# A change to a kernel

A Trainium2 kernel in Tile for eight cores. Each change is traced through the code before it is run; then its result is given, and at the end why.

## The inputs

From the reference program:

~~~python
kernel_name = 'mk_decoder_postln_d1_seqx_r4_5496be'
~~~

The reference program's inputs, by name, type and shape, before any split over the cores:

~~~text
x: bfloat16 [8, 112, 512]
ctx_1024: bfloat16 [8, 375, 256]
L0_attn_wq: bfloat16 [512, 512]
L0_attn_wk: bfloat16 [512, 512]
L0_attn_wv: bfloat16 [512, 512]
L0_attn_wo: bfloat16 [512, 512]
L0_xattn_Wq: bfloat16 [512, 2048]
L0_xattn_Wk: bfloat16 [256, 2048]
L0_xattn_Wv: bfloat16 [256, 2048]
L0_xattn_Wo: bfloat16 [2048, 512]
L0_xattn_gq: bfloat16 [128]
L0_xattn_gk: bfloat16 [128]
L0_ffn_gate_w: bfloat16 [8, 512]
L0_ffn_gate_bias: bfloat16 [8]
L0_ffn_shared_gw: bfloat16 [1408, 512]
L0_ffn_shared_dw: bfloat16 [512, 704]
L0_ffn_up_w: bfloat16 [8, 704, 512]
L0_ffn_down_w: bfloat16 [8, 512, 352]
~~~

## The kernel

This version passes the check below.

~~~python
from contextlib import ExitStack
import concourse.bass as bass
import concourse.tile as tile
from concourse import mybir
from concourse.replica_groups import get_cc_xor_peer_info, get_hbm_peer
F32 = mybir.dt.float32
BF = mybir.dt.bfloat16
U32 = mybir.dt.uint32
ALU = mybir.AluOpType
ACTF = mybir.ActivationFunctionType
AX = mybir.AxisListType
ENG = mybir.EngineType
T = 112
D = 512
H = 16
HD = 32
XD = 128
KV = 375
CD = 256
E_ = 8
EH = 4
HID = 352
HS = 704
KT = [(0, 128), (128, 128), (256, 119)]
NEG = -1.0e30
VG = (0, 1, 2)
NG = (0,)
MESH = ("core_a", "core_b", "hbm")
class Plan:
    LAG = {"PE": 0.2, "ACT": 0.13, "DVE": 0.13, "POOL": 0.2, "DMA": 0.0}
    def __init__(self, caps):
        self.caps, self.steps, self.writers, self.users = caps, [], {}, {}
        self.late = 0.0
    def loaded(self, token, t):
        self.step({"DMA": t}, None, w=(token,))
    def step(self, eng, fn, r=(), w=(), take=(), use=(), spare=0):
        i = len(self.steps)
        deps = {d for tok in r for d in self.writers[tok]}
        for tok in w:
            self.writers.setdefault(tok, []).append(i)
        for b in (*take, *use):
            self.users.setdefault(b, set()).add(i)
        self.steps.append((eng, fn, deps, take, (*take, *use), spare, self.late))
    def emit(self, order, idle_fn):
        engines = {"P": "PE", "A": "ACT", "D": "DVE", "V": "POOL"}
        words = order.split()
        todo = {i for i, (eng, *_) in enumerate(self.steps) if "DMA" not in eng}
        assert sorted(int(w[1:]) for w in words if w != "-") == sorted(todo)
        for w in words:
            if w == "-":
                idle_fn()
            else:
                self.steps[int(w[1:])][1](engines[w[0]])
ORDER = """
P17 P61 D18 P19 P23 P21 D20 D24 D22 P76 P80 D77 P92 A81 P68 A78 D93 P96 A69 D82 P72 D94 A97 P25 A70 D73 D98 A74 P84
D26 P71 P88 A85 P75 P27 D86 A89 D90 P79 P83 P87 A28 P91 P95 P99 P292 P29 A100 D293 P30 P34 P32 D31 P38 D35 A40 D33 P36
P101 D39 A43 P41 D102 D37 V103 A46 P44 D42 - D45 P52 - V104 P53 A49 P47 P119 D48 P111 D120 V106 P50 A112 P107 D121 A51
P54 P152 D108 V105 A113 P55 D109 A153 P127 D56 P123 A128 D58 P135 A124 P57 P115 D129 A125 D136 P59 P146 D60 P110 D116
P114 A147 P62 D137 D117 P162 D63 P154 A163 P131 A64 D155 P150 A132 D65 P118 P122 A151 P160 D133 P66 A161 P126 P158 D67
P165 A159 P257 A166 A167 P168 P130 D259 P134 P138 A169 P172 P170 A139 P195 D173 D171 A258 P140 A196 D174 P260 P178
D141 A197 P156 D179 V144 A261 P198 P200 D157 A175 P180 P264 P262 D181 A199 P271 V145 P148 A176 D265 P207 A149 D182
P202 D263 V143 A184 D177 P226 A183 D266 V142 D203 A267 D185 P269 A227 - - D272 - A268 P186 P229 D270 - A187 - P190
D201 A230 P188 - D273 A228 D191 P209 - D189 P164 A274 D210 P233 P192 A275 D204 D208 P238 A205 D234 P231 P240 A193 D232
P277 P279 A206 D276 P281 D211 D235 P194 D278 A236 D280 D282 A213 D241 P283 A212 D239 P285 D284 A237 P215 D242 D214
D286 P219 A244 P222 P217 D220 A243 P287 D216 D218 P288 A223 D245 P246 D289 P248 A247 P250 D249 P221 A251 D290 P253
D224 P252 A254 P225 D255 P256 P291
"""
def input_shard_spec():
    return {
        "x": (MESH, None, None),
        "ctx_1024": (MESH, None, None),
        "L0_ffn_up_w": ("hbm", None, None),
        "L0_ffn_down_w": ("hbm", None, None),
    }
def kernel(tc, ins, outs):
    nc = tc.nc
    ins = {k: v[tuple(slice(None) for _ in v.shape)] for k, v in ins.items()}
    outs = [o[tuple(slice(None) for _ in o.shape)] for o in outs]
    x_d = ins["x"][0]
    ctx_d = ins["ctx_1024"][0]
    out_d = outs[0]
    with (
        tc.sbuf_pool(name="const", bufs=1) as cp,
        tc.sbuf_pool(name="wts", bufs=1) as wp,
        tc.sbuf_pool(name="act", bufs=1) as ap,
        tc.sbuf_pool(name="work", bufs=2) as kp,
        tc.psum_pool(name="ps", bufs=1) as pp,
        tc.manual_schedule(engines={ENG.PE, ENG.Activation, ENG.DVE, ENG.SP}),
        ExitStack() as stack,
    ):
        def bank(tag, bufs):
            def alloc(shape, dt=F32):
                return pp.tile(shape, dt, tag=tag, bufs=bufs, name="ps_" + tag)
            return alloc
        sc = mm = ac = py = bank("ps", 8)
        mmul = nc.tensor.matmul
        dve, act = nc.vector, nc.scalar
        act.preload_act_table_set("natural_log_exp_and_others")
        load = nc.sync.dma_start
        x_sb = ap.tile([T, D], BF, name="x_sb", tag="x_sb")
        load(out=x_sb[:], in_=x_d)
        ctx_sb = ap.tile([128, 3, CD], BF, name="ctx_sb")
        load(out=ctx_sb[:, 0:2, :], in_=ctx_d[0:256, :].rearrange("(t p) c -> p t c", p=128))
        load(out=ctx_sb[0:119, 2, :], in_=ctx_d[256:375, :])
        w_attn = wp.tile([128, 4, 4, D], BF, name="w_attn", tag="w_attn")
        wT = {n: w_attn[:, i] for i, n in enumerate(("wq", "wk", "wv", "wo"))}
        Wk = wp.tile([128, 2, 2048], BF, name="Wk")
        Wv = wp.tile([128, 2, 2048], BF, name="Wv")
        Wq = wp.tile([128, 4, 2048], BF, name="Wq", tag="Wq")
        big = {"Wk": Wk, "Wv": Wv, "Wq": Wq}
        for n in ("Wk0", "wq", "wk", "wv", "Wq0", "Wk1", "Wv0", "wo", "Wv1", "Wq1", "Wo"):
            if n == "Wo":
                Wo = wp.tile([128, 16, D], BF, name="Wo", tag="w_attn")
                load(out=Wo[:], in_=ins["L0_xattn_Wo"].rearrange("(c p) n -> p c n", p=128))
            elif n in wT:
                load(out=wT[n], in_=ins["L0_attn_" + n], transpose=True)
            else:
                cols = slice(1024 * int(n[2]), 1024 * int(n[2]) + 1024)
                load(out=big[n[:2]][:, :, cols], in_=ins["L0_xattn_" + n[:2]][:, cols].rearrange("(c p) n -> p c n", p=128))
        gwT = wp.tile([128, 4, 2 * HS], BF, name="gwT")
        load(out=gwT[:], in_=ins["L0_ffn_shared_gw"], transpose=True)
        dwT = wp.tile([128, 6, D], BF, name="dwT")
        dw = ins["L0_ffn_shared_dw"]
        load(out=dwT[:, 0:5, :], in_=dw[:, 0:640], transpose=True)
        load(out=dwT[:, 5:6, :], in_=dw[:, 576:704], transpose=True)
        upT = []
        dnT = wp.tile([128, 3, EH * D], BF, name="dnT")
        dsrc = ins["L0_ffn_down_w"].rearrange("e c h -> (e c) h")
        for i in range(2):
            u = wp.tile([128, 4, 2 * HS], BF, name=f"upT{i}", tag="Wq" if i else "upT0")
            load(out=u[:], in_=ins["L0_ffn_up_w"][2 * i:2 * i + 2].rearrange("e h c -> (e h) c"), transpose=True)
            upT += [u[:, :, 0:HS], u[:, :, HS:2 * HS]]
            if i == 0:
                load(out=dnT[:, 0:2, :], in_=dsrc[:, 0:256], transpose=True)
                load(out=dnT[:, 2:3, :], in_=dsrc[:, 224:352], transpose=True)
        warm = cp.tile([128, 512], BF, name="warm")
        dve.memset(warm[:], 0.0)
        ident = cp.tile([128, 128], BF, name="ident")
        dve.memset(ident[:], 0.0)
        nc.gpsimd.affine_select(
            out=ident[:], in_=ident[:], compare_op=ALU.not_equal, fill=1.0, base=0,
            pattern=[[-1, 128]], channel_multiplier=1,
        )
        mq = cp.tile([T, 4, T], BF, name="mq")
        dve.memset(mq[:], 0.0)
        nc.gpsimd.affine_select(
            out=mq[:], in_=mq[:], compare_op=ALU.is_ge, fill=NEG, base=32,
            pattern=[[0, 4], [-1, T]], channel_multiplier=1,
        )
        eps = cp.tile([128, 2], F32, name="eps")
        dve.memset(eps[:, 0:1], 1e-5)
        dve.memset(eps[:, 1:2], 128e-5)
        ones = cp.tile([128, 128], BF, name="ones")
        dve.memset(ones[:], 1.0)
        nm1 = ap.tile([T, H], F32, name="nm1")
        rk = ap.tile([128, 2, 3, 2, 128], BF, name="rk")
        dve.memset(rk[:], 0.0)
        v1 = ap.tile([T, H, HD + 1], BF, name="v1", tag="v1")
        nc.gpsimd.memset(v1[:, :, HD:HD + 1], 1.0)
        gq = cp.tile([128, 1], BF, name="gq")
        gk = cp.tile([128, 1], BF, name="gk")
        nc.gpsimd.dma_start(out=gq[:], in_=ins["L0_xattn_gq"].unsqueeze(1))
        nc.gpsimd.dma_start(out=gk[:], in_=ins["L0_xattn_gk"].unsqueeze(1))
        gate_sb = cp.tile([E_, D], BF, name="gate_sb")
        nc.gpsimd.dma_start(out=gate_sb[:], in_=ins["L0_ffn_gate_w"])
        gbias = cp.tile([T, E_], BF, name="gbias")
        nc.gpsimd.dma_start(out=gbias[:], in_=ins["L0_ffn_gate_bias"].partition_broadcast(T))
        iota8 = cp.tile([T, E_], F32, name="iota8")
        nc.gpsimd.iota(iota8[:], pattern=[[1, E_]], base=0, channel_multiplier=0,
                       allow_small_or_imprecise_dtypes=True)
        g2 = cp.tile([128, 1], F32, name="g2")
        nc.gpsimd.tensor_tensor(out=g2[:], in0=gq[:], in1=gk[:], op=ALU.mult)
        libw = cp.tile([128, 8], BF, name="libw")
        nc.gpsimd.partition_broadcast(libw[:], warm[0:1, 0:8])
        my_e = (dve.partition_id() & 1) * EH
        def keep_warm(p, n):
            for _ in range(n):
                mmul(p[:], warm[:, 0:128], warm[:], start=True, stop=True, skip_group_check=True)
        keep_warm(mm([128, 512]), 8)
        def transposes(p, src, rows, chunks):
            for c in chunks:
                nc.tensor.transpose(p[:, c, :], src[0:rows, c * 128:(c + 1) * 128], ident[0:rows, 0:rows])
        def ln_stats(r):
            st = kp.tile([T, 6], F32, name="st")
            mv = kp.tile([T, 2], F32, name="mv")
            dve.bn_stats(out=st[:], in_=r[:])
            dve.bn_aggr(out=mv[:], in_=st[:])
            return mv
        def ln_rstd(mv):
            rstd = kp.tile([T, 1], F32, name="rstd")
            act.activation(out=rstd[:], in_=mv[:, 1:2], func=ACTF.Ln, bias=eps[0:T, 0:1])
            act.activation(out=rstd[:], in_=rstd[:], func=ACTF.Exp, scale=-0.5)
            return rstd
        def ln_out(o, r, mv, rstd):
            dve.tensor_scalar(out=o, in0=r[:], scalar1=mv[:, 0:1], scalar2=rstd[:], op0=ALU.subtract, op1=ALU.mult)
        def ln_centred(o, r, mv):
            c = ap.tile([T, D], BF, name="centred", tag="v1")
            dve.tensor_scalar(out=c[:], in0=r[:], scalar1=mv[:, 0:1], scalar2=None, op0=ALU.subtract)
            rstd = ln_rstd(mv)
            dve.tensor_scalar(out=o[:], in0=c[:], scalar1=rstd[:], scalar2=None, op0=ALU.mult)
        plan = Plan({"ps": 7, "sq": 6, "sn": 6, "Pn": 3, "PT": 2, "PC": 2, "sqq": 2, "lr": 2})
        for token, at in (
            ("ident", 3.0), ("mq", 3.4), ("gate", 10.0), ("x", 2.9), ("ctx", 3.4), ("wq", 5.4), ("wk", 7.5), ("wv", 9.6),
            ("Wk0", 11.3), ("Wk1", 12.9), ("wo", 14.7), ("Wv0", 16.3), ("Wv1", 17.9), ("Wq0", 21.1), ("Wq1", 24.3), ("Wo", 30.7), ("g2", 8.0),
        ):
            plan.loaded(token, at)
        t_ = {}
        def ps(key):
            return ("ps", key)
        def pe(us, fn, **k):
            plan.step({"PE": us}, lambda e: fn(), **k)
        def on_dve(us, fn, **k):
            plan.step({"DVE": us}, lambda e: fn(), **k)
        def on_act(us, fn, **k):
            plan.step({"ACT": us}, lambda e: fn(), **k)
        def copy(a_us, d_us, out, in_, **k):
            plan.step({"ACT": a_us, "DVE": d_us},
                      lambda e: (act.copy if e == "ACT" else dve.tensor_copy)(out=out(), in_=in_()), **k)
        def new(key, shape, dt=F32):
            t_[key] = mm(shape, dt)
            return t_[key]
        def tile_(name, shape, dt=BF):
            return ap.tile(shape, dt, name=name, tag=name)
        xT = tile_("xT", [128, 4, T])
        pe(0.25, lambda: transposes(new("xT", [128, 4, T], BF), x_sb, T, range(4)), r=("x", "ident"), w=("xT_p",), take=(ps("xT"),))
        on_dve(0.3, lambda: dve.tensor_copy(out=xT[:], in_=t_["xT"][:]), r=("xT_p",), w=("xT",), use=(ps("xT"),))
        ctxT = tile_("ctxT", [128, 2, 384])
        def ctx_T(t, k0, n):
            p = new(f"ctxT{t}", [128, 2, 128], BF)
            for c in range(2):
                nc.tensor.transpose(p[:, c, 0:n], ctx_sb[0:n, t, c * 128:(c + 1) * 128], ident[0:n, 0:n])
        for t, (k0, n) in enumerate(KT):
            pe(0.12, lambda t=t, k0=k0, n=n: ctx_T(t, k0, n), r=("ctx", "ident"), w=(f"ctxT_p{t}",), take=(ps(f"ctxT{t}"),))
            on_dve(0.2, lambda t=t, k0=k0, n=n: dve.tensor_copy(out=ctxT[:, :, k0:k0 + n], in_=t_[f"ctxT{t}"][:, :, 0:n]),
                   r=(f"ctxT_p{t}",), w=("ctxT",), use=(ps(f"ctxT{t}"),))
        qT = tile_("qT", [128, 4, T])
        kT = tile_("kT", [128, 4, T])
        def proj(key, w):
            p = new(key, [128, 4, T])
            for m in range(4):
                for c in range(4):
                    mmul(p[:, m, :], w[:, c, m * 128:(m + 1) * 128], xT[:, c, :], start=(c == 0), stop=(c == 3))
        pe(0.85, lambda: proj("q", wT["wq"]), r=("xT", "wq"), w=("q_p",), take=(ps("q"),))
        on_dve(0.53, lambda: dve.tensor_scalar(out=qT[:], in0=t_["q"][:], scalar1=HD ** -0.5, scalar2=None, op0=ALU.mult),
               r=("q_p",), w=("qT",), use=(ps("q"),))
        pe(0.85, lambda: proj("k", wT["wk"]), r=("xT", "wk"), w=("k_p",), take=(ps("k"),))
        copy(0.42, 0.53, lambda: kT[:], lambda: t_["k"][:], r=("k_p",), w=("kT",), use=(ps("k"),))
        def heads1(key, l, r_, cs, is_):
            for c in cs:
                for i in is_:
                    r = slice(32 * i, 32 * i + 32)
                    mmul(t_[f"{key}{i}"][:, c, :], l[r, c, :], r_[r, c, :], start=(c == 0), stop=False, skip_group_check=True)
        def all_heads():
            for i in range(4):
                new(f"S{i}", [T, 4, T])
            heads1("S", qT, kT, range(4), range(4))
        def shut_q(i):
            mmul(t_[f"S{i}"][:, :, 33:T], ident[0:T, 0:T], mq[:, :, 33:T], start=False, stop=True, skip_group_check=True)
        pe(0.3, all_heads, r=("qT", "kT"), w=("S",), take=tuple(ps(f"S{i}") for i in range(4)))
        for i in range(4):
            pe(0.2, lambda i=i: shut_q(i), r=("S", "mq"), w=(f"Sm{i}",), use=(ps(f"S{i}"),))
            on_dve(0.53, lambda i=i: dve.tensor_reduce(out=nm1[:, 4 * i:4 * i + 4], in_=t_[f"S{i}"][:], axis=AX.X, op=ALU.max, negate=True),
                   r=(f"Sm{i}",), w=(f"nm1{i}",), use=(ps(f"S{i}"),))
        def v_proj():
            p = new("v", [T, D])
            for c in range(4):
                mmul(p[:], xT[:, c, :], wT["wv"][:, c, :], start=(c == 0), stop=(c == 3))
        pe(1.05, v_proj, r=("xT", "wv"), w=("v_p",), take=(ps("v"),))
        copy(0.48, 0.6, lambda: v1[:, :, 0:HD], lambda: t_["v"][:].rearrange("p (h d) -> p h d", h=H), r=("v_p",), w=("v1",), use=(ps("v"),))
        P1 = tile_("P1", [T, 4, 4, T])
        P1T = tile_("P1T", [T, 4, 4, T])
        def numer1(i):
            for c in range(4):
                act.activation(out=P1[:, i, c, :], in_=t_[f"S{i}"][:, c, :], func=ACTF.Exp, bias=nm1[:, 4 * i + c:4 * i + c + 1])
        def p1_T(i):
            p = new(f"PT1{i}", [T, 4, T], BF)
            for c in range(4):
                nc.tensor.transpose(p[:, c, :], P1[:, i, c, :], ident[0:T, 0:T])
        for i in range(4):
            on_act(1.1, lambda i=i: numer1(i), r=(f"nm1{i}",), w=(f"P1n{i}",), use=(ps(f"S{i}"),))
            pe(0.24, lambda i=i: p1_T(i), r=(f"P1n{i}", "ident"), w=(f"P1p{i}",), take=(ps(f"PT1{i}"),))
            copy(0.42, 0.3, lambda i=i: P1T[:, i], lambda i=i: t_[f"PT1{i}"][:], r=(f"P1p{i}",), w=(f"P1{i}",), use=(ps(f"PT1{i}"),))
        o1 = tile_("o1", [T, D])
        o1v = o1[:].rearrange("p (h d) -> p h d", h=H)
        o1T = tile_("o1T", [128, 4, T])
        pv_seen = set()
        def pv1(i):
            if not pv_seen:
                new("po0", [T, 8, HD + 1])
                new("po1", [T, 8, HD + 1])
            for c in range(4):
                h = 4 * c + i
                mmul(t_[f"po{c // 2}"][:, h % 8, :], P1T[:, i, c, :], v1[:, h, :], start=(not pv_seen and c % 2 == 0), stop=(len(pv_seen) == 3),
                     skip_group_check=True)
            pv_seen.add(i)
        for i in range(4):
            po = (ps("po0"), ps("po1"))
            pe(0.2, lambda i=i: pv1(i), r=(f"P1{i}", "v1") + ((f"PV{i - 1}",) if i else ()), w=(f"PV{i}", "PV"),
               **({"use": po} if i else {"take": po}))
        def o1_half(half):
            rs = kp.tile([T, 8, 1], F32, name="rs")
            p = t_[f"po{half}"]
            dve.reciprocal(out=rs[:], in_=p[:, :, HD:HD + 1])
            dve.tensor_tensor(out=o1v[:, 8 * half:8 * half + 8, :], in0=p[:, :, 0:HD],
                              in1=rs[:].to_broadcast([T, 8, HD]), op=ALU.mult)
        for half in range(2):
            on_dve(0.58, lambda half=half: o1_half(half), r=("PV",), w=(f"o1{half}",), use=(ps(f"po{half}"),))
            pe(0.12, lambda half=half: transposes(t_["o1T"] if half else new("o1T", [128, 4, T], BF), o1, T, (2 * half, 2 * half + 1)),
               r=(f"o1{half}",) + (("o1T_p",) if half else ()), w=("o1T_p",), **({"use": (ps("o1T"),)} if half else {"take": (ps("o1T"),)}))
        on_dve(0.3, lambda: dve.tensor_copy(out=o1T[:], in_=t_["o1T"][:]), r=("o1T_p",), w=("o1T",), use=(ps("o1T"),))
        pe(0.28, lambda: mmul(new("y1", [T, D])[:], ident[0:T, 0:T], x_sb[:], start=True, stop=False), r=("x", "ident"), w=("y1i",), take=(ps("y1"),), spare=5)
        def wo1():
            for c in range(4):
                mmul(t_["y1"][:], o1T[:, c, :], wT["wo"][:, c, :], start=False, stop=(c == 3))
        pe(1.05, wo1, r=("o1T", "wo", "y1i"), w=("y1",), use=(ps("y1"),))
        x1b = tile_("x1b", [T, D])
        x1T = tile_("x1T", [128, 4, T])
        on_dve(0.85, lambda: t_.update(mv1=ln_stats(t_["y1"])), r=("y1",), w=("mv1",), use=(ps("y1"),))
        on_act(0.45, lambda: t_.update(rstd1=ln_rstd(t_["mv1"])), r=("mv1",), w=("rstd1",))
        on_dve(0.72, lambda: ln_out(x1b[:], t_["y1"], t_["mv1"], t_["rstd1"]), r=("rstd1", "mv1"), w=("x1b",), use=(ps("y1"),))
        pe(0.25, lambda: transposes(new("x1T", [128, 4, T], BF), x1b, T, range(4)), r=("x1b",), w=("x1T_p",), take=(ps("x1T"),))
        on_dve(0.3, lambda: dve.tensor_copy(out=x1T[:], in_=t_["x1T"][:]), r=("x1T_p",), w=("x1T",), use=(ps("x1T"),))
        k2 = ap.tile([128, H, 384], BF, name="k2", tag="k2")
        rb = [tile_(f"rb{i}", [128, 2, KV]) for i in range(8)]
        def k_proj(h):
            p = new(f"K{h}", [128, KV])
            for c in range(2):
                mmul(p[:], Wk[:, c, h * 128:(h + 1) * 128], ctxT[:, c, 0:KV], start=(c == 0), stop=(c == 1))
        def k_sq(e, h):
            t_[f"sq{h}"] = kp.tile([128, KV], BF, name="sq", bufs=6)
            if e == "DVE":
                dve.tensor_tensor(out=t_[f"sq{h}"][:], in0=k2[:, h, 0:KV], in1=k2[:, h, 0:KV], op=ALU.mult)
            else:
                act.activation(out=t_[f"sq{h}"][:], in_=k2[:, h, 0:KV], func=ACTF.Square)
        def k_ss(h):
            hf, j = divmod(h, 8)
            if f"ss{hf}" not in t_:
                new(f"ss{hf}", [128, 3, 8])
            for t, (k0, n) in enumerate(KT):
                mmul(t_[f"ss{hf}"][0:n, t, j:j + 1], t_[f"sq{h}"][:, k0:k0 + n], ones[:, 0:1], start=True, stop=True, skip_group_check=True)
        def k_rsq(hf):
            lr = kp.tile([128, 3, 8], F32, name="lr")
            for t0, t1, n in ((0, 2, 128), (2, 3, 119)):
                act.activation(out=lr[0:n, t0:t1], in_=t_[f"ss{hf}"][0:n, t0:t1], func=ACTF.Ln, scale=1.0 / XD, bias=eps[0:n, 0:1])
                act.activation(
                    out=rk[0:n, hf, t0:t1].rearrange("p t s (i z) -> p t s i z", i=4)[:, :, :, :, 0:1],
                    in_=lr[0:n, t0:t1].rearrange("p t (i s z) -> p t s i z", s=2, z=1), func=ACTF.Exp, scale=-0.5)
        def k_rT(hf):
            p = new(f"rk{hf}", [128, 2, 384], BF)
            for s in range(2):
                for t, (k0, n) in enumerate(KT):
                    nc.tensor.transpose(p[:, s, k0:k0 + n], rk[0:n, hf, t, s, :], ident[0:n, 0:n])
        rkT = [tile_(f"rkT{hf}", [128, 2, 384]) for hf in range(2)]
        for hf in range(2):
            plan.late = 4.0 * hf
            for h in range(8 * hf, 8 * hf + 8):
                pe(0.4, lambda h=h, hf=hf: k_proj(h), r=("ctxT", f"Wk{hf}"), w=(f"K_p{h}",), take=(ps(f"K{h}"),), spare=2)
                copy(0.36, 0.46, lambda h=h: k2[:, h, 0:KV], lambda h=h: t_[f"K{h}"][:], r=(f"K_p{h}",), w=(f"K{h}",), use=(ps(f"K{h}"),))
                plan.step({"DVE": 0.27, "ACT": 0.5}, lambda e, h=h: k_sq(e, h), r=(f"K{h}",), w=(f"sq{h}",), take=(("sq", h),))
                pe(0.1, lambda h=h: k_ss(h), r=(f"sq{h}",) + ((f"ss{hf}",) if h % 8 else ()), w=(f"ss{hf}",),
                   **({"use": (ps(f"ss{hf}"), ("sq", h))} if h % 8 else {"take": (ps(f"ss{hf}"),), "use": (("sq", h),)}))
            on_act(0.85, lambda hf=hf: k_rsq(hf), r=(f"ss{hf}",), w=(f"rk{hf}",), use=(ps(f"ss{hf}"),))
            pe(0.4, lambda hf=hf: k_rT(hf), r=(f"rk{hf}", "ident"), w=(f"rkT_p{hf}",), take=(ps(f"rk{hf}"),))
            on_dve(0.46, lambda hf=hf: dve.tensor_copy(out=rkT[hf][:, :, 0:KV], in_=t_[f"rk{hf}"][:, :, 0:KV]),
                   r=(f"rkT_p{hf}",), w=(f"rkT{hf}",), use=(ps(f"rk{hf}"),))
            for i in range(4):
                plan.step({"POOL": 1.12}, lambda e, hf=hf, i=i: nc.gpsimd.partition_broadcast(rb[4 * hf + i][:], rkT[hf][32 * i:32 * i + 1, :, 0:KV]),
                          r=(f"rkT{hf}",), w=(f"rb{4 * hf + i}",))
        V = {m: ap.tile([128, 3, 512], BF, name=f"V{m}") for m in VG}
        def v2_proj(m, t):
            k0, n = KT[t]
            p = new(f"V{m}{t}", [128, 512])
            for c in range(2):
                mmul(p[0:n, :], ctxT[:, c, k0:k0 + n], Wv[:, c, 512 * m:512 * m + 512], start=(c == 0), stop=(c == 1))
        for m in VG:
            plan.late = 4.0 * m
            for t, (k0, n) in enumerate(KT):
                pe(0.53, lambda m=m, t=t: v2_proj(m, t), r=("ctxT", f"Wv{m // 2}"), w=(f"V_p{m}{t}",), take=(ps(f"V{m}{t}"),), spare=2)
                copy(0.48, 0.6, lambda m=m, t=t, n=n: V[m][0:n, t, :], lambda m=m, t=t, n=n: t_[f"V{m}{t}"][0:n, :],
                     r=(f"V_p{m}{t}",), w=(f"V{m}",), use=(ps(f"V{m}{t}"),))
        plan.late = 0.0
        def q_proj(g):
            p = new(f"Q{g}", [128, 4, T])
            for j in range(4):
                h = 4 * g + j
                for c in range(4):
                    mmul(p[:, j, :], Wq[:, c, h * 128:(h + 1) * 128], x1T[:, c, :], start=(c == 0), stop=(c == 3))
        def q_sq(g):
            t_[f"sqq{g}"] = kp.tile([128, 4, T], BF, name="sqq")
            act.activation(out=t_[f"sqq{g}"][:], in_=t_[f"Q{g}"][:], func=ACTF.Square)
        def q_gain(e, g):
            t_[f"q2{g}"] = kp.tile([128, 4, T], BF, name="q2", bufs=4)
            if e == "DVE":
                dve.tensor_scalar(out=t_[f"q2{g}"][:], in0=t_[f"Q{g}"][:], scalar1=g2[:], scalar2=None, op0=ALU.mult)
            else:
                act.activation(out=t_[f"q2{g}"][:], in_=t_[f"Q{g}"][:], func=ACTF.Copy, scale=g2[:])
        def q_ss(g):
            p = new(f"qs{g}", [T, 4])
            for j in range(4):
                mmul(p[:, j:j + 1], t_[f"sqq{g}"][:, j, :], ones[:, 0:1], start=True, stop=True, skip_group_check=True)
        def q_rsq(g):
            r = t_[f"rq{g}"] = kp.tile([T, 4], F32, name="rq", bufs=4)
            act.activation(out=r[:], in_=t_[f"qs{g}"][:], func=ACTF.Ln, bias=eps[0:T, 1:2])
            act.activation(out=r[:], in_=r[:], func=ACTF.Exp, scale=-0.5)
        def score(g, j):
            mmul(new(f"X{g}{j}", [T, KV])[:], t_[f"q2{g}"][:, j, :], k2[:, 4 * g + j, 0:KV], start=True, stop=True)
        def score_max(g, j):
            if f"smax{g}" not in t_:
                t_[f"smax{g}"] = kp.tile([T, 4], F32, name="smax", bufs=4)
                t_[f"ssum{g}"] = kp.tile([T, 4], F32, name="ssum", bufs=4)
            t_[f"sn{g}{j}"] = kp.tile([T, KV], F32, name="sn", bufs=6)
            dve.tensor_tensor_reduce(out=t_[f"sn{g}{j}"][:], in0=t_[f"X{g}{j}"][:], in1=rb[2 * g + j // 2][0:T, j % 2, :],
                                     scale=t_[f"rq{g}"][:, j:j + 1], scalar=-3.0e38, op0=ALU.mult, op1=ALU.max,
                                     accum_out=t_[f"smax{g}"][:, j:j + 1])
        def neg(g, jj):
            m = t_[f"smax{g}"][:, 2 * jj:2 * jj + 2]
            dve.tensor_scalar(out=m, in0=m, scalar1=-1.0, scalar2=None, op0=ALU.mult)
        def numer(g, j):
            if f"Pn{g}" not in t_:
                t_[f"Pn{g}"] = kp.tile([T, 4, KV], BF, name="Pn", bufs=3)
            act.activation(out=t_[f"Pn{g}"][:, j, :], in_=t_[f"sn{g}{j}"][:], func=ACTF.Exp, bias=t_[f"smax{g}"][:, j:j + 1],
                           accum_out=t_[f"ssum{g}"][:, j:j + 1])
        def norm(g, jj):
            sl = slice(2 * jj, 2 * jj + 2)
            ssum, P = t_[f"ssum{g}"], t_[f"Pn{g}"]
            dve.reciprocal(out=ssum[:, sl], in_=ssum[:, sl])
            for j in (2 * jj, 2 * jj + 1):
                dve.tensor_scalar(out=P[:, j, :], in0=P[:, j, :], scalar1=ssum[:, j:j + 1], scalar2=None, op0=ALU.mult)
        def inv_sum(g):
            inv = t_[f"inv{g}"] = kp.tile([T, 4], BF, name="inv", bufs=4)
            with nc.allow_low_precision("bf16 weights"):
                dve.reciprocal(out=inv[:], in_=t_[f"ssum{g}"][:])
        def spread(g):
            t_[f"R{g}s"] = kp.tile([128, 4, T], BF, name="Rs")
            p = new(f"R{g}", [128, 4, T])
            for j in range(4):
                mmul(p[:, j, :], t_[f"inv{g}"][:, j:j + 1].to_broadcast([T, 128]), ident[0:T, 0:T], start=(j == 0), stop=(j == 3))
        def p_T(g, t):
            k0, n = KT[t]
            if f"PT{g}" not in t_:
                t_[f"PT{g}"] = kp.tile([128, 3, 4, T], BF, name="PT")
            p = new(f"PTp{g}{t}", [128, 4, T], BF)
            for j in range(4):
                nc.tensor.transpose(p[0:n, j, :], t_[f"Pn{g}"][:, j, k0:k0 + n], ident[0:T, 0:T])
        def o_heads(g):
            p = new(f"O{g}", [128, 4, T])
            for j in range(4):
                for t, (k0, n) in enumerate(KT):
                    mmul(p[:, j, :], V[g][0:n, t, j * 128:(j + 1) * 128], t_[f"PT{g}"][0:n, t, j, :], start=(t == 0), stop=(t == 2))
        def p_ctx(g, cc):
            if f"PC{g}" not in t_:
                t_[f"PC{g}"] = kp.tile([128, 2, 4, T], BF, name="PC")
            p = new(f"PCp{g}{cc}", [128, 4, T])
            for t, (k0, n) in enumerate(KT):
                mmul(p[:], ctx_sb[0:n, t, cc * 128:(cc + 1) * 128], t_[f"PT{g}"][0:n, t], start=(t == 0), stop=(t == 2))
        def o_proj(g):
            p = new(f"O{g}", [128, 4, T])
            for j in range(4):
                h = 4 * g + j
                for cc in range(2):
                    mmul(p[:, j, :], Wv[:, cc, h * 128:(h + 1) * 128], t_[f"PC{g}"][:, cc, j, :], start=(cc == 0), stop=(cc == 1))
        def y_init():
            p = new("y2", [T, D])
            mmul(p[:], ident[0:T, 0:T], x1b[:], start=True, stop=False)
        pe(0.27, y_init, r=("x1b",), w=("y2",), take=(ps("y2"),))
        y_done = []
        def y_add(g):
            y_done.append(g)
            for j in range(4):
                mmul(t_["y2"][:], o2T[g][:, j, :], Wo[:, 4 * g + j, :], start=False, stop=(len(y_done) == 4 and j == 3))
        o2T = [tile_(f"o2T{g}", [128, 4, T]) for g in range(4)]
        for g in range(4):
            plan.late = 4.0 * g
            pe(0.92, lambda g=g: q_proj(g), r=("x1T", f"Wq{g // 2}"), w=(f"Q{g}",), take=(ps(f"Q{g}"),), spare=1)
            on_act(0.42, lambda g=g: q_sq(g), r=(f"Q{g}",), w=(f"sqq{g}",), take=(("sqq", g),), use=(ps(f"Q{g}"),))
            plan.step({"DVE": 0.59, "ACT": 0.52}, lambda e, g=g: q_gain(e, g), r=(f"Q{g}", "g2"), w=(f"q2{g}",), use=(ps(f"Q{g}"),))
            pe(0.15, lambda g=g: q_ss(g), r=(f"sqq{g}",), w=(f"qs{g}",), take=(ps(f"qs{g}"),), use=(("sqq", g),))
            on_act(0.42, lambda g=g: q_rsq(g), r=(f"qs{g}",), w=(f"rq{g}",), use=(ps(f"qs{g}"),))
            for jj in range(2):
                js = (2 * jj, 2 * jj + 1)
                for j in js:
                    pe(0.2, lambda g=g, j=j: score(g, j), r=(f"q2{g}", f"K{4 * g + j}"), w=(f"X{g}{j}",), take=(ps(f"X{g}{j}"),), spare=1)
                    on_dve(0.53, lambda g=g, j=j: score_max(g, j), r=(f"X{g}{j}", f"rq{g}", f"rb{2 * g + jj}"), w=(f"sn{g}{j}", f"sm{g}{jj}"),
                           take=(("sn", (g, j)),), use=(ps(f"X{g}{j}"),))
                on_dve(0.08, lambda g=g, jj=jj: neg(g, jj), r=(f"sm{g}{jj}",), w=(f"nm{g}{jj}",))
                for j in js:
                    first = {"take": (("Pn", g),)} if j == 0 else {}
                    on_act(0.6, lambda g=g, j=j: numer(g, j), r=(f"nm{g}{jj}", f"sn{g}{j}") + ((f"n{g}0",) if j else ()), w=(f"n{g}{jj}",),
                           use=(("sn", (g, j)),) + ((("Pn", g),) if j else ()), **first)
                if g in NG:
                    on_dve(0.66, lambda g=g, jj=jj: norm(g, jj), r=(f"n{g}{jj}",), w=(f"P{g}{jj}",), use=(("Pn", g),))
            if g not in NG:
                on_dve(0.08, lambda g=g: inv_sum(g), r=(f"n{g}0", f"n{g}1"), w=(f"dg{g}",))
            for t, (k0, n) in enumerate(KT):
                first = {"take": (ps(f"PTp{g}{t}"), ("PT", g)), "use": (("Pn", g),)} if t == 0 else {"take": (ps(f"PTp{g}{t}"),), "use": (("Pn", g), ("PT", g))}
                pe(0.24, lambda g=g, t=t: p_T(g, t), r=((f"P{g}0", f"P{g}1") if g in NG else (f"n{g}0", f"n{g}1")) + ((f"PTp{g}0",) if t else ()), w=(f"PTp{g}{t}",), **first)
                copy(0.42, 0.3, lambda g=g, t=t, n=n: t_[f"PT{g}"][0:n, t], lambda g=g, t=t, n=n: t_[f"PTp{g}{t}"][0:n],
                     r=(f"PTp{g}{t}",), w=(f"PT{g}",), use=(ps(f"PTp{g}{t}"), ("PT", g)))
            if g in VG:
                pe(0.69, lambda g=g: o_heads(g), r=(f"PT{g}", f"V{g}"), w=(f"O{g}",), take=(ps(f"O{g}"),), use=(("PT", g),))
            else:
                for cc in range(2):
                    first = {"take": (ps(f"PCp{g}{cc}"), ("PC", g)), "use": (("PT", g),)} if cc == 0 else {"take": (ps(f"PCp{g}{cc}"),), "use": (("PT", g), ("PC", g))}
                    pe(0.69, lambda g=g, cc=cc: p_ctx(g, cc), r=(f"PT{g}", "ctx") + ((f"PCp{g}0",) if cc else ()), w=(f"PCp{g}{cc}",), **first)
                    copy(0.42, 0.53, lambda g=g, cc=cc: t_[f"PC{g}"][:, cc], lambda g=g, cc=cc: t_[f"PCp{g}{cc}"][:],
                         r=(f"PCp{g}{cc}",), w=(f"PC{g}",), use=(ps(f"PCp{g}{cc}"), ("PC", g)))
                pe(0.46, lambda g=g: o_proj(g), r=(f"PC{g}", f"Wv{g // 2}"), w=(f"O{g}",), take=(ps(f"O{g}"),), use=(("PC", g),))
            if g in NG:
                copy(0.42, 0.53, lambda g=g: o2T[g][:], lambda g=g: t_[f"O{g}"][:], r=(f"O{g}",), w=(f"o2T{g}",), use=(ps(f"O{g}"),))
            else:
                pe(0.23, lambda g=g: spread(g), r=(f"dg{g}", f"PTp{g}0"), w=(f"R{g}",), take=(ps(f"R{g}"),))
                copy(0.42, 0.53, lambda g=g: t_[f"R{g}s"][:], lambda g=g: t_[f"R{g}"][:], r=(f"R{g}",), w=(f"R{g}s",), use=(ps(f"R{g}"),))
                on_dve(0.53, lambda g=g: dve.tensor_tensor(out=o2T[g][:], in0=t_[f"O{g}"][:], in1=t_[f"R{g}s"][:], op=ALU.mult),
                       r=(f"O{g}", f"R{g}s"), w=(f"o2T{g}",), use=(ps(f"O{g}"),))
            pe(1.05, lambda g=g: y_add(g), r=(f"o2T{g}", "Wo", "y2"), w=("y2",), use=(ps("y2"),))
        plan.late = 0.0
        gateT = cp.tile([128, 4, E_], BF, name="gateT")
        def gate_T():
            p = new("gate", [128, 4, E_], BF)
            for c in range(4):
                nc.tensor.transpose(p[:, c, :], gate_sb[:, c * 128:(c + 1) * 128], ident[0:E_, 0:E_])
        pe(0.2, gate_T, r=("gate", "ident"), w=("gate_p",), take=(ps("gate"),), spare=4)
        on_dve(0.08, lambda: dve.tensor_copy(out=gateT[:], in_=t_["gate"][:]), r=("gate_p",), use=(ps("gate"),))
        idle_ps = mm([128, 512])
        def idle():
            mmul(idle_ps[:, 0:256], warm[:, 0:128], warm[:, 0:256], start=True, stop=True, skip_group_check=True)
        plan.emit(ORDER, idle)
        py2 = t_["y2"]
        mv2 = ln_stats(py2)
        keep_warm(mm([128, 512]), 8)
        x2b = ap.tile([T, D], BF, name="x2b", tag="o1")
        ln_centred(x2b, py2, mv2)
        act.preload_act_table_set("silu_and_others")
        x2T = ap.tile([128, 4, T], BF, name="x2T")
        for chunks, copy_to in ((range(0, 2), dve.tensor_copy), (range(2, 4), act.copy)):
            p = ac([128, 4, T], BF)
            transposes(p, x2b, T, chunks)
            sl = slice(chunks[0], chunks[-1] + 1)
            copy_to(out=x2T[:, sl, :], in_=p[:, sl, :])
        OTHER = {0: (1, 32), 1: (2, 64), 3: (2, 32)}
        HOME = {0: 256, 1: 288, 3: 256}
        AWAY = {0: 256, 1: 288, 3: 256}
        upC = wp.tile([128, 4, 2, 3, 128], BF, name="upC", tag="Wk")
        C = {0: 0, 1: 1, 3: 2}
        def up_part(copy_to, k, e, lo, hi, h0):
            copy_to(out=upC[:, :, :, C[k], lo:hi],
                    in_=upT[e].rearrange("p c (g h) -> p c g h", g=2)[:, :, :, h0:h0 + hi - lo])
        def pack_early():
            g = nc.gpsimd.tensor_copy
            up_part(g, 0, 0, 32, 128, HOME[0])
            up_part(g, 0, 1, 0, 32, AWAY[0])
            up_part(g, 1, 1, 64, 128, HOME[1])
            for k in (0, 1, 3):
                e, n = OTHER[k]
                g(out=dnT[0:n, 2, k * D:(k + 1) * D], in_=dnT[AWAY[k] - 224:AWAY[k] - 224 + n, 2, e * D:(e + 1) * D])
        def pack_late():
            up_part(dve.tensor_copy, 1, 2, 0, 64, AWAY[1])
            up_part(dve.tensor_copy, 3, 2, 0, 32, AWAY[3])
            up_part(dve.tensor_copy, 3, 3, 32, 128, HOME[3])
        x2Tn = ap.tile([128, 4, T], BF, name="x2Tn")
        got = ap.tile([T, D], BF, name="got", tag="P1")
        every = ap.tile([T, 7, D], BF, name="every", tag="k2")
        nc.gpsimd.memset(every[:], 0.0)
        pack_early()
        exchange = tc.collective(replica_groups=[list(range(8))], shared_outs=[x2Tn[:], got[:], every[:]], sems=4)
        cc = stack.enter_context(exchange)
        def swap(dst, src, recv):
            for arm in tc.SwitchCoreId([ENG.Pool]):
                to = get_hbm_peer(arm.pa)
                cc.remote_dma(dst, src, remote_sem=recv, pid=to.peer_pid,
                              routing_id=to.peer_routing_id, dma_engine_mask=to.peer_dma_mask)
            cc.wait_inc(recv, to.peer_dma_mask.bit_count(), acquire=[dst])
        swap(x2Tn[:], x2T[:], cc.sems[0])
        def router(xt, name, dt):
            plg = ac([T, E_])
            for c in range(4):
                mmul(plg[:], xt[:, c, :], gateT[:, c, :], start=(c == 0), stop=(c == 3))
            sig = kp.tile([T, E_], F32, name="sig")
            act.activation(out=sig[:], in_=plg[:], func=ACTF.Tanh, scale=0.5)
            bia = kp.tile([T, E_], F32, name="bia")
            m8 = kp.tile([T, 8], F32, name="m8")
            i8 = kp.tile([T, 8], U32, name="i8")
            f8 = kp.tile([T, 8], F32, name="f8")
            we = kp.tile([T, E_], F32, name="we")
            w0 = kp.tile([T, E_], F32, name="w0")
            den = kp.tile([T, 1], F32, name="den")
            mine = ap.tile([T, EH], dt, name=name)
            def rank():
                dve.tensor_scalar(out=sig[:], in0=sig[:], scalar1=0.5, scalar2=0.5, op0=ALU.mult, op1=ALU.add)
                dve.tensor_tensor(out=bia[:], in0=sig[:], in1=gbias[:], op=ALU.add)
                dve.max(out=m8[:], in_=bia[:])
            def pick():
                dve.max_index(out=i8[:], in_max=m8[:], in_values=bia[:])
                dve.tensor_copy(out=f8[:], in_=i8[:])
                dve.scalar_tensor_tensor(out=w0[:], in0=iota8[:], scalar=f8[:, 0:1], in1=sig[:], op0=ALU.is_equal, op1=ALU.mult)
                dve.scalar_tensor_tensor(out=we[:], in0=iota8[:], scalar=f8[:, 1:2], in1=sig[:], op0=ALU.is_equal, op1=ALU.mult)
            def scale():
                dve.tensor_tensor(out=we[:], in0=we[:], in1=w0[:], op=ALU.add)
                dve.tensor_reduce(out=den[:], in_=we[:], axis=AX.X, op=ALU.add)
                dve.reciprocal(out=den[:], in_=den[:])
                dve.tensor_scalar(out=mine[:], in0=we[:, bass.ds(my_e, EH)], scalar1=den[:], scalar2=None, op0=ALU.mult)
            return mine, (rank, pick, scale)
        def glu(xt, gate, up):
            pgt = sc([128, 3, T])
            put = mm([128, 3, T])
            for pt, ws in ((pgt, gate), (put, up)):
                for k, w in enumerate(ws):
                    for c in range(4):
                        mmul(pt[:, k, :], w(c), xt[:, c, :], start=(c == 0), stop=(c == 3))
            return pgt, put, len(gate)
        def gated(products):
            n = products[2]
            sg = kp.tile([128, 3, T], BF, name="sg")
            act.activation(out=sg[:, 0:n], in_=products[0][:, 0:n], func=ACTF.Silu)
            return sg
        def hidden(products, wt=None, sg=None):
            _, put, n = products
            sg = sg or gated(products)
            if wt is not None:
                dve.tensor_tensor(out=sg[:, 0:n], in0=sg[:, 0:n], in1=wt, op=ALU.mult)
            h = kp.tile([128, 3, T], BF, name="hT", bufs=3)
            dve.tensor_tensor(out=h[:, 0:n], in0=put[:, 0:n], in1=sg[:, 0:n], op=ALU.mult)
            return h
        hc = [0, 128, 256, 384, 512, 576]
        hk = [128, 128, 128, 128, 64, 128]
        def glu_s(half):
            ks = hc[3 * half:3 * half + 3]
            cols = lambda k0: (lambda c: gwT[:, c, k0:k0 + 128])
            return hidden(glu(x2T, [cols(HS + k) for k in ks], [cols(k) for k in ks]))
        def down_s(pd, half, h):
            for k in range(3):
                i = 3 * half + k
                mmul(pd[:], h[0:hk[i], k, :], dwT[0:hk[i], i, :], start=(i == 0), stop=False)
        size = {0: 3, 1: 3, 2: 2, 3: 3}
        def glu_e(e, xt):
            cols = lambda k0: (lambda c: upT[e][:, c, k0:k0 + 128])
            mixed = lambda g: (lambda c: upC[:, c, g, C[e]])
            ws = [[cols(g * HID), cols(g * HID + 128)] + ([mixed(g)] if e in C else []) for g in range(2)]
            return glu(xt, *ws)
        def down_e(pd, e, h, first, last):
            for k in range(size[e]):
                mmul(pd[:], h[:, k, :], dnT[:, k, e * D:(e + 1) * D], start=(first and k == 0), stop=(last and k == size[e] - 1))
        def spread_weights(w, name, tag, pool):
            pw = sc([128, EH, T])
            for i in range(EH):
                mmul(pw[:, i, :], w[:, i:i + 1].to_broadcast([T, 128]), ident[0:T, 0:T], start=(i == 0), stop=(i == EH - 1))
            wc = pool.tile([128, 11, T], BF, name=name, tag=tag)
            out, k = {}, 0
            for e in ORDER_E:
                out[e] = wc[:, k:k + size[e], :]
                act.copy(out=out[e], in_=pw[:, e:e + 1, :].to_broadcast([128, size[e], T]))
                if e in OTHER:
                    o, n = OTHER[e]
                    act.copy(out=wc[0:n, k + 2, :], in_=pw[0:n, o, :])
                k += size[e]
            return out
        accn = ap.tile([T, D], BF, name="accn", tag="x1")
        ORDER_E = (0, 1, 3, 2)
        h0 = glu_s(0)
        h1 = glu_s(1)
        we, steps = router(x2T, "we", BF)
        for f in steps:
            f()
        acc = py([T, D])
        down_s(acc, 0, h0)
        products = glu_e(0, x2T)
        sg = gated(products)
        down_s(acc, 1, h1)
        wc = spread_weights(we, "wc", "Wv", wp)
        h = hidden(products, wc[0], sg)
        wen, steps = router(x2Tn, "wen", BF)
        for f in steps:
            f()
        accn_ps = py([T, D])
        res = ap.tile([T, D], BF, name="res")
        own, e, wcn = True, 0, None
        for nxt in [(False, i) for i in ORDER_E] + [(True, i) for i in ORDER_E[1:]] + [None]:
            if nxt == (True, ORDER_E[-1]):
                dve.tensor_tensor(out=res[:], in0=x2b[:], in1=got[:], op=ALU.add)
            if nxt is None:
                mmul(acc[:], ident[0:T, 0:T], res[:], start=False, stop=False)
            else:
                products = glu_e(nxt[1], x2T if nxt[0] else x2Tn)
                sg = gated(products)
            last = e == ORDER_E[-1]
            if wcn is None:
                down_e(acc, e, h, False, False)
                wcn = spread_weights(wen, "wcn", "rk", ap)
                pack_late()
            else:
                down_e(acc if own else accn_ps, e, h, not own and e == 0, last)
            if nxt:
                hn = hidden(products, (wc if nxt[0] else wcn)[nxt[1]], sg)
            if not own and last:
                dve.tensor_copy(out=accn[:], in_=accn_ps[:])
                swap(got[:], accn[:], cc.sems[1])
            if nxt:
                h, (own, e) = hn, nxt
        act.preload_act_table_set("natural_log_exp_and_others")
        y = ap.tile([T, D], BF, name="y", tag="x_sb")
        mv3 = ln_stats(acc)
        ln_centred(y, acc, mv3)
        load(out=out_d[0], in_=y[:])
        parts = ((1, 4), (4, 8))
        for arm in tc.SwitchCoreId([ENG.Pool]):
            rank = arm.logical % 8
            for i, (lo, hi) in enumerate(parts):
                recv = cc.sems[2 + i]
                if lo <= rank < hi:
                    to = get_cc_xor_peer_info(arm.logical, rank, node_id_4=arm.node_id_4)
                    cc.remote_dma(every[:, rank - 1], y[:], remote_sem=recv, pid=to.peer_pid,
                                  routing_id=to.peer_routing_id, dma_engine_mask=to.peer_dma_mask)
                elif rank == 0:
                    inc = 0
                    for r in range(lo, hi):
                        back = get_cc_xor_peer_info(arm.logical + r, r, node_id_4=arm.node_id_4)
                        inc += back.peer_dma_mask.bit_count()
                    cc.wait_inc(recv, inc, acquire=[every[:, lo - 1:hi - 1]])
        for lo, hi in parts:
            load(out=out_d[lo:hi].rearrange("r p f -> p r f"), in_=every[:, lo - 1:hi - 1])
~~~

## The check

Each version is built for the chip and then run in the instruction-level simulator with its race detector on. The run must end, and the outputs must be finite and agree with the reference within bounds. A version can fail by a data race, a semaphore race, a deadlock, NaN or inf, wrong values, a read of memory that it has not written, or a refusal by the build. The simulator fills memory that was never written with NaN and refuses most reads of bytes that still belong to an earlier tile. Tile gives a tile its slot at its first write; tiles of one tag take their slots in the order in which the code first writes them, while other ready work may be reordered; a deadlock over slots is found when the kernel is built. The race detector takes semaphore waits and drains, with what follows from them, as order. Queue order serves between TensorE's matmuls and transposes, except in the row-tile case below; on another engine it does not order a compute instruction's write after an earlier compute instruction's read, whatever the distance. It also counts as data races, when nothing orders them, two engines on one PSUM bank and 32-partition quadrant, reads included; two matmuls from different row tiles of one tiling mode into one bank and quadrant; and two Pool instructions in which different Q7 cores both read or both write the same 16 partitions, the cores being counted from each operand's start partition. A wait on an engine's compute instruction covers its earlier compute instructions. Most reads of SBUF or PSUM bytes last written under another tensor's name are refused, padding included.

## Change 1, to the kernel above

~~~diff
--- before.py
+++ after.py
@@ -546,7 +546,7 @@
             copy_to(out=upC[:, :, :, C[k], lo:hi],
                     in_=upT[e].rearrange("p c (g h) -> p c g h", g=2)[:, :, :, h0:h0 + hi - lo])
         def pack_early():
-            g = nc.gpsimd.tensor_copy
+            g = dve.tensor_copy
             up_part(g, 0, 0, 32, 128, HOME[0])
             up_part(g, 0, 1, 0, 32, AWAY[0])
             up_part(g, 1, 1, 64, 128, HOME[1])
@@ -561,7 +561,6 @@
         got = ap.tile([T, D], BF, name="got", tag="P1")
         every = ap.tile([T, 7, D], BF, name="every", tag="k2")
         nc.gpsimd.memset(every[:], 0.0)
-        pack_early()
         exchange = tc.collective(replica_groups=[list(range(8))], shared_outs=[x2Tn[:], got[:], every[:]], sems=4)
         cc = stack.enter_context(exchange)
         def swap(dst, src, recv):
@@ -644,18 +643,16 @@
             pw = sc([128, EH, T])
             for i in range(EH):
                 mmul(pw[:, i, :], w[:, i:i + 1].to_broadcast([T, 128]), ident[0:T, 0:T], start=(i == 0), stop=(i == EH - 1))
-            wc = pool.tile([128, 11, T], BF, name=name, tag=tag)
-            out, k = {}, 0
+            wc = pool.tile([128, EH, 3, T], BF, name=name, tag=tag)
             for e in ORDER_E:
-                out[e] = wc[:, k:k + size[e], :]
-                act.copy(out=out[e], in_=pw[:, e:e + 1, :].to_broadcast([128, size[e], T]))
+                act.copy(out=wc[:, e, 0:size[e]], in_=pw[:, e:e + 1, :].to_broadcast([128, size[e], T]))
                 if e in OTHER:
                     o, n = OTHER[e]
-                    act.copy(out=wc[0:n, k + 2, :], in_=pw[0:n, o, :])
-                k += size[e]
-            return out
+                    act.copy(out=wc[0:n, e, 2], in_=pw[0:n, o])
+                yield wc[:, e, 0:size[e]]
         accn = ap.tile([T, D], BF, name="accn", tag="x1")
         ORDER_E = (0, 1, 3, 2)
+        pack_early()
         h0 = glu_s(0)
         h1 = glu_s(1)
         we, steps = router(x2T, "we", BF)
@@ -666,31 +663,38 @@
         products = glu_e(0, x2T)
         sg = gated(products)
         down_s(acc, 1, h1)
-        wc = spread_weights(we, "wc", "Wv", wp)
+        spread = spread_weights(we, "wc", "Wv", wp)
+        wc = {0: next(spread)}
         h = hidden(products, wc[0], sg)
+        pack_late()
         wen, steps = router(x2Tn, "wen", BF)
+        accn_ps = py([T, D])
+        res = ap.tile([T, D], BF, name="res")
+        n0 = glu_e(0, x2Tn)
+        s0 = gated(n0)
         for f in steps:
             f()
-        accn_ps = py([T, D])
-        res = ap.tile([T, D], BF, name="res")
-        own, e, wcn = True, 0, None
-        for nxt in [(False, i) for i in ORDER_E] + [(True, i) for i in ORDER_E[1:]] + [None]:
+        down_e(acc, 0, h, False, False)
+        for e in ORDER_E[1:]:
+            wc[e] = next(spread)
+        n1 = glu_e(ORDER_E[1], x2Tn)
+        s1 = gated(n1)
+        spread = spread_weights(wen, "wcn", "rk", ap)
+        h = hidden(n0, next(spread), s0)
+        own, e = False, 0
+        for nxt in [(False, i) for i in ORDER_E[1:]] + [(True, i) for i in ORDER_E[1:]] + [None]:
             if nxt == (True, ORDER_E[-1]):
                 dve.tensor_tensor(out=res[:], in0=x2b[:], in1=got[:], op=ALU.add)
             if nxt is None:
                 mmul(acc[:], ident[0:T, 0:T], res[:], start=False, stop=False)
+            elif nxt == (False, ORDER_E[1]):
+                hn = hidden(n1, next(spread), s1)
             else:
                 products = glu_e(nxt[1], x2T if nxt[0] else x2Tn)
                 sg = gated(products)
+                hn = hidden(products, wc[nxt[1]] if nxt[0] else next(spread), sg)
             last = e == ORDER_E[-1]
-            if wcn is None:
-                down_e(acc, e, h, False, False)
-                wcn = spread_weights(wen, "wcn", "rk", ap)
-                pack_late()
-            else:
-                down_e(acc if own else accn_ps, e, h, not own and e == 0, last)
-            if nxt:
-                hn = hidden(products, (wc if nxt[0] else wcn)[nxt[1]], sg)
+            down_e(acc if own else accn_ps, e, h, not own and e == 0, last)
             if not own and last:
                 dve.tensor_copy(out=accn[:], in_=accn_ps[:])
                 swap(got[:], accn[:], cc.sems[1])
~~~

### Trace

1. Hunks in order.
 - `pack_early` now copies with `dve.tensor_copy` instead of the Pool copy. It touches upC (tag "Wk") and dnT chunk 2.
 - Its call moves from before `exchange` to just before `glu_s(0)`.
 - `spread_weights` becomes a generator over a `[128, EH, 3, T]` tile (tags "Wv" and "rk") and holds its PSUM tile `pw` across yields.
 - `pack_late` moves up, before the second router.
 - `n0`, `n1`, `s0`, `s1` are computed ahead, and own expert 0's `down_e` leaves the loop.
 - In the loop `hidden` is now issued before `down_e`. Semaphores are unchanged.

2. Is the new DVE copy legal in `g(out=dnT[0:n, 2, ...], in_=dnT[AWAY[k] - 224:...])`? k=0 reads partitions 32:64 and writes 0:32. k=1 reads 64:128 and writes 0:64. k=3 reads 32:64 and writes 0:32. All are bf16 in SBUF with one tensor input and starts on quadrant boundaries. The Trainium skill's VectorE page ties the hang between Vector instructions to an instruction with two SBUF tensor inputs in different quadrants. A copy has one, and a differing output quadrant only makes an instruction held. The `up_part` form already runs on DVE in `pack_late` with the same pattern. The operands are legal.

3. Is there a hazard inside `pack_early`? k=0 reads dnT[32:64, 2, 512:1024], and k=1 then writes dnT[0:64, 2, 512:1024], so the write must follow the read. DVE queue order would not supply that. Both are ordinary accesses to one tile, however, and Tile records write-after-read pairs and adds the semaphore wait. The k=1 source, columns 1024:1536, is never written by the copies; k=3 writes 1536:2048. Values come out as before: rows 256..287 of expert 1 go under expert 0, then rows 288..351 of expert 2 go under expert 1.

4. Readers of the packed bytes. `glu_e(0, x2T)` reads upC slot 0: `up_part(g, 0, 0, 32, 128, ...)` fills 32:128 and `up_part(g, 0, 1, 0, 32, ...)` fills 0:32, both now issued earlier on DVE and tracked. `n1 = glu_e(ORDER_E[1], x2Tn)` reads upC slot 1: 64:128 from `pack_early`, 0:64 from `pack_late()`, which stands before it. Slot 2 (expert 3) comes wholly from `pack_late`. No column is read before it is written.

5. What waits went with the Pool copies? Pool formerly waited for upT0 and dnT before `exchange`; now only the `every` memset precedes it there. The x2T send still depends on the x2T copies, and `got` and `every` carry their slot dependencies through `shared_outs`. Could a remote send now overlap the transposing loads of upT or dnT? The loads are traced earlier, and Tile serialises transposes against remote sends. The old copies never read upT1 either, so they were not what kept that load apart.

6. Could DVE block for ever? `pack_early` waits for upT0 and dnT, whose loads reuse no slot, and for the Wk slot, last read in `k_proj`. `pack_late` waits for upT1 in the Wq slot, last read in `q_proj`. None of these needs a later DVE instruction.

7. Generator by hand. First trip: `wc = {0: next(spread)}` issues four matmuls into pw, then copies expert 0 and its 32-partition part. The next three calls yield 1, 3, 2, and `for e in ORDER_E[1:]` stores them under 1, 3, 2. For wcn, `next(spread)` inside `h = hidden(n0, ...)` gives 0; trip nxt=(False,1) gives 1; (False,3) gives 3; (False,2) gives 2. Keys match. Expert 2's third slot is unwritten, and `yield wc[:, e, 0:size[e]]` excludes it. wc takes 4·3·112·2 = 2688 bytes, against 8192 for Wv and 3072 for rk. The name `spread` rebinds the attention helper, but `plan.emit` has finished calling that.

8. The weights behind them. pw reads `we` at the first `next`, before the second router's steps write `wen`, so even a shared slot would be safe. The second `next(spread)` chain follows `for f in steps: f()`, so wen exists.

9. PSUM slots, eight of tag "ps". At pw2's first write these may still be live: acc, put of n0, put of n1; n1's gate tile is read by `s1`, already issued. That is four with pw2. Before it, around `n0`, acc, pw, plg, pgt and put make five. In a middle trip, nxt=(False,3): acc, accn_ps, pw2 and two new tiles make five. The old code kept acc live across many more than eight allocations, so slots come from free ones and not by strict rotation. There is no slot cycle here.

10. SBUF rings. `sg` has two slots: s0 follows glu_s(1)'s, and s1 follows own expert 0's, whose reader `h = hidden(products, wc[0], sg)` is already issued. The loop's next sg takes s0's slot after `hidden(n0, ...)`. `hT` has three: each new h needs the one three back, whose `down_s` or `down_e` is issued earlier. For example, at nxt=(False,1) `hn` takes h1's slot, read by `down_s(acc, 1, h1)`. Both rings close.

11. Cross-engine order. PE: pw, plg, n0, down_e own 0, n1, pw2. ACT: wc[0], Tanh, s0, the remaining wc copies, s1, wcn[0]. DVE: hidden own 0, pack_late, router steps, hidden n0. pw2 needs the router steps, which need Tanh, which needs plg and so x2Tn. Every edge points forward. x2Tn comes from the first swap, which needs nothing after it.

12. Accumulation. Processed in the loop: F0, F1, F3, F2, T1, T3, T2. accn_ps starts at F0 (`not own and e == 0`) and stops at F2; it is then copied and swapped while nxt=(True,1). Own 0 enters acc beforehand with no start flag, after `down_s` started acc. At nxt=(True,2) res reads `got`; at None the res matmul precedes T2's stop. Each expert is added once per token set, and `if nxt: h, (own, e) = hn, nxt` never uses a stale hn.

13. Forecast: no fault was found. The riskiest new access is the DVE write of dnT[0:64, 2, 512:1024] after the DVE read of part of it. It is closed by Tile's tracking of both `g(out=dnT[...], in_=dnT[...])` accesses. The residual risk is the earlier start of the exchange beside the transposing loads. The version is expected to pass.

Verdict before the run: it passes the check (chance of passing: 83 in 100).

### Result

The version passed the check.

## Why change 1 passed

A near version read memory that it had not written, or went out of bounds:

~~~text
concourse.bass_interp.WorkerFailure: Worker process crashed during simulation: 1 (exit code 1), 2 (exit code 1), 3 (exit code 1), 4 (exit code 1), 5 (exit code 1), 6 (exit code 1), 7 (exit code 1), 8 (exit code 1)
Worker 1 raised RuntimeError: Attempt to read data for sbuf tensor upC_1067 (id: 142) accessed memory that's potentially conflicting with
- Wk_118 (line 107, id: 9)
(The other workers' errors are in this exception's `raised`, and on stderr.)
~~~

From that version to this one:

~~~diff
--- before.py
+++ after.py
@@ -653,4 +653,5 @@
         accn = ap.tile([T, D], BF, name="accn", tag="x1")
         ORDER_E = (0, 1, 3, 2)
+        pack_early()
         h0 = glu_s(0)
         h1 = glu_s(1)
@@ -666,4 +667,5 @@
         wc = {0: next(spread)}
         h = hidden(products, wc[0], sg)
+        pack_late()
         wen, steps = router(x2Tn, "wen", BF)
         accn_ps = py([T, D])
@@ -678,5 +680,4 @@
         n1 = glu_e(ORDER_E[1], x2Tn)
         s1 = gated(n1)
-        pack_late()
         spread = spread_weights(wen, "wcn", "rk", ap)
         h = hidden(n0, next(spread), s0)
~~~

The fragile place is upC. It takes tag "Wk", so its slot earlier held the cross-attention weights, and `glu_e` reads it through `upC[:, c, g, C[e]]`. The deciding rule, from the check and the message, is that most reads of bytes still held under another tensor's name are refused.

The change moves both the fills and the reads. In this version `pack_early()` stands before `h0 = glu_s(0)`. It fills all 128 columns of slot 0 (32:128 and 0:32) and columns 64:128 of slot 1 before `products = glu_e(0, x2T)`. `pack_late()` fills slot 1's columns 0:64 and all of slot 2 before `n1 = glu_e(ORDER_E[1], x2Tn)`.

In the near version nothing called `pack_early()`, and `pack_late()` stood after `s1 = gated(n1)`. Slot 0 was therefore never written, and slot 1 was read before any fill. The message names upC and Wk, though not the instruction. The first such read in code order is `glu_e(0, x2T)`, so that is the likely one. Restoring only one of the two calls was not run.

Moving the copies to DVE is legal: each is a bf16 SBUF copy with one tensor input. The overlap in dnT, where k=0 reads [32:64, 2, 512:1024] and k=1 then writes [0:64, 2, 512:1024], is ordered by Tile's dependency tracking.

On a chip. No chip run of this version is shown, and a pass in the simulator leaves that open.

The trace in hindsight. The forecast was right. Step 4 decided it: it lists who writes each column of upC slots 0, 1 and 2 and finds every write ahead of its read, which is exactly what the near version lacked. Step 13 ranks the dnT overlap as riskiest, while the near version broke on upC. The pass settles the doubts about the generator's keys and the PSUM slots. The check as printed names no fault for transposing loads beside remote sends, so the pass does not settle the doubt about the earlier exchange. Step 5 rested on unprinted builder behaviour for the `shared_outs` dependencies and for serialising transposes against remote sends.

To carry over. When a change moves the calls that fill a tile sharing a tag with an earlier tensor, or moves its readers earlier, list for each sub-block the call that writes it and check that this call is still made, and before the first read.
